# A change to a kernel

A Trainium2 kernel in Tile. Each change is traced through the code before it is run; then its result is given, and at the end why.

## The inputs

From the reference program:

~~~python
kernel_name = 'mk_cond_seq_d4_seqx_r4_2796f5'
~~~

The reference program's inputs, by name, type and shape:

~~~text
x: float32 [4, 512, 288]
cond_1152: float32 [4, 288]
L0_cond_w_adaln: float32 [288, 1728]
L0_cond_b_adaln: float32 [1728]
L0_cond_w_qkv: float32 [288, 864]
L0_cond_b_qkv: float32 [864]
L0_cond_w_proj: float32 [288, 288]
L0_cond_b_proj: float32 [288]
L0_cond_w_gate: float32 [288, 4]
L0_cond_w1: float32 [4, 288, 1152]
L0_cond_b1: float32 [4, 1152]
L0_cond_w2: float32 [4, 1152, 288]
L0_cond_b2: float32 [4, 288]
L1_cond_W_qkv: float32 [288, 864]
L1_cond_b_qkv: float32 [864]
L1_cond_W_proj: float32 [288, 288]
L1_cond_b_proj: float32 [288]
L1_cond_W_fc1: float32 [288, 1152]
L1_cond_b_fc1: float32 [1152]
L1_cond_W_fc2: float32 [1152, 288]
L1_cond_b_fc2: float32 [288]
L1_cond_W_ada: float32 [288, 1728]
L1_cond_b_ada: float32 [1728]
L2_cond_qkv_w: float32 [288, 864]
L2_cond_qkv_b: float32 [864]
L2_cond_proj_w: float32 [288, 288]
L2_cond_proj_b: float32 [288]
L2_cond_fc1_w: float32 [288, 1152]
L2_cond_fc1_b: float32 [1152]
L2_cond_fc2_w: float32 [1152, 288]
L2_cond_fc2_b: float32 [288]
L2_cond_ada_w: float32 [288, 1728]
L2_cond_ada_b: float32 [1728]
L3_cond_qkv_w: float32 [288, 864]
L3_cond_qkv_b: float32 [864]
L3_cond_out_w: float32 [288, 288]
L3_cond_out_b: float32 [288]
L3_cond_w1: float32 [288, 1152]
L3_cond_b1: float32 [1152]
L3_cond_w2: float32 [1152, 288]
L3_cond_b2: float32 [288]
L3_cond_ada_w: float32 [288, 1728]
L3_cond_ada_b: float32 [1728]
~~~

## The kernel

This version passes the check below. Parts that the changes do not touch are left out, as marked.

~~~python
from contextlib import ExitStack
import numpy as np
import concourse.bass as bass
import concourse.tile as tile
from concourse import mybir
from concourse._compat import with_exitstack
from concourse.masks import make_identity
F32 = mybir.dt.float32
AF = mybir.ActivationFunctionType
ALU = mybir.AluOpType
AX = mybir.AxisListType
B, S, C = 4, 512, 288
NH, HD = 16, 18
NE = 4
FF = 4 * C
P = 128
KP = 96
NK = C // KP
HP = 32
HG = P // HP
NG = NH // HG
NT = B * S // P
TB = S // P
NF = FF // P
NL = 4
EPS = 1e-6
ONE = HD
SCALE = HD**-0.5
OVER_HEADS = 2
KF = 2
RC = C - KF * P
NR = 3
CX = KF * P + NR * RC
HO = HD + 1
UQ = 2 * HG * HO
NQ = NG * UQ
NQB = -(-NQ // P)
LEAD = 6
N_UNITS = B * NG
N_STEPS = N_UNITS * TB
ATT_GAPS = 2 * (LEAD + N_STEPS + 1)
MLP_GAPS = 2 * NF
# ... lines 43 to 49 stand in the diff
@with_exitstack
def tile_dit_blocks(ctx: ExitStack, tc: tile.TileContext, x_in, cond_t, sel_den, sel_b, w_gate, layers, out):
    nc = tc.nc
    const = ctx.enter_context(tc.tile_pool(name="const", bufs=1))
    wpool = ctx.enter_context(tc.tile_pool(name="wpool", bufs=1))
    work = ctx.enter_context(tc.tile_pool(name="work", bufs=2))
    small = ctx.enter_context(tc.tile_pool(name="small", bufs=2))
    psum = ctx.enter_context(tc.tile_pool(name="psum", bufs=1, space=bass.MemoryType.PSUM))
    dram = ctx.enter_context(tc.tile_pool(name="dram", bufs=2, space=bass.MemoryType.DRAM))
    ctx.enter_context(tc.manual_schedule())
    banks = psum.tile([P, 8, 512], F32, name="banks")
    n_layers = len(layers)
    flow = {"now": 0, "turn": 0, "others": (6, 7), "credit": 0.0, "rate": 0.0}
    chain, beside = [], []
    ready = {}
    products, lanes, loads, spreads = [], [], [], []
    open_product, open_lane, open_load, open_spread = [], [], [], []
    WAIT = "wait"
    BANK = "bank"
    def mark(key, delay=1):
        ready[key] = flow["now"] + delay
    def other():
        flow["turn"] += 1
        free = flow["others"]
        return banks[:, free[flow["turn"] % len(free)], :]
    def task(where, due, reads, gen):
        where.append((due, reads, gen))
        where.sort(key=lambda item: item[0])
    def take(where, late_only):
        for i, (due, reads, gen) in enumerate(where):
            if late_only and due > flow["now"]:
                return None
            if all(ready.get(key, 1 << 30) <= flow["now"] for key in reads):
                return where.pop(i)
        return None
    def fill(where, started, us):
        while True:
            if not started:
                item = take(where, us <= 0)
                if item is None:
                    return
                started.append(item)
            if us <= 0 and started[0][0] > flow["now"]:
# ... lines 93 to 95 left out
            except StopIteration:
                started.pop()
                continue
            if took is WAIT:
                return
            us -= took
    def gap(us):
        flow["now"] += 1
        before = flow["turn"]
        wanted = any(item[1] for item in chain)
        fill(products, open_product, 0.0 if wanted else us)
        used = flow["turn"] != before or bool(open_product)
        fill(lanes, open_lane, 0.7)
        fill(loads, open_load, 1000.0)
        fill(spreads, open_spread, 1000.0)
        if chain or beside:
            close()
            follow(used)
    def follow(used):
        flow["credit"] = min(flow["credit"] + flow["rate"], 3.0)
        bank = [not used]
        def piece(item):
# ... lines 118 to 122 left out
            if cost is None:
                (chain if item in chain else beside).remove(item)
                return False
            if cost is BANK:
                item[1] = True
                return piece(item)
            if cost is WAIT:
                return False
            flow["credit"] -= cost
# ... lines 132 to 135 left out
        for item in list(beside):
            while flow["credit"] > 0 and piece(item):
                pass
        for item in list(chain):
            while flow["credit"] > 0 and piece(item):
                pass
    def rebase(start):
        for key in ready:
            ready[key] += start - flow["now"]
        flow["now"] = start
    def close():
        while open_product:
            if next(open_product[0][2], None) is None:
                open_product.pop()
    silu_c = const.tile([P, KF + 1, B], F32, name="silu_c")
    nc.sync.dma_start(silu_c[:, :KF, :], cond_t[: KF * P, :].rearrange("(k p) b -> p k b", p=P))
    nc.sync.dma_start(silu_c[:RC, KF, :], cond_t[KF * P :, :])
# ... lines 153 to 157 left out
    ones = const.tile([P, P], F32, name="ones")
    nc.gpsimd.memset(ones, 1.0)
# ... lines 160 to 162 left out
    spreads_of = [const.tile([P, 2, S], F32, name=f"qk{i}") for i in range(4)]
# ... lines 164 to 169 left out
    nc.scalar.activation(silu_c[:RC, KF], silu_c[:RC, KF], AF.Silu)
    w_att = {l: {} for l in range(n_layers)}
    def load_attention(l):
        w, t = layers[l], w_att[l]
        wqk = wpool.tile([P, NK, NQ + C], F32, tag="wqk", name=f"wqk{l}")
        if l == OVER_HEADS:
# ... lines 176 to 178 left out
        else:
            src = w["wqk"].rearrange("(k p) s (h d) -> p k s h d", p=KP, d=HP)
            bias = w["bqk"].rearrange("(o j d) s g -> o s g j d", o=1, d=HP)
            t["wqk"] = wqk[:, :, :NQ]
            wv = t["wv"] = wqk[:, :, NQ:]
            for g in range(NG):
                for s in range(2):
                    at = slice(g * UQ + s * HG * HO, g * UQ + (s + 1) * HG * HO)
# ... lines 187 to 191 left out
                    nc.sync.dma_start(
                        wqk[KP : KP + 1, NK - 1, at].rearrange("p (j d) -> p j d", d=HO), bias[:, s, g, :, :HO]
# ... lines 194 to 199 left out
    def load_projection(l):
# ... lines 201 to 203 left out
        if l == OVER_HEADS:
# ... lines 205 to 217 left out
    w_mlp = {}
# ... lines 219 to 224 left out
    def load_mlp(l, e):
# ... lines 226 to 228 left out
        for i in range(NF // 3):
            full = wpool.tile([P, KF, f], F32, tag="w1", bufs=4, name=f"w1_{l}_{e}_{i}")
# ... lines 231 to 235 left out
            w2 = wpool.tile([P, 3, C], F32, tag="w2", bufs=4, name=f"w2_{l}_{e}_{i}")
            nc.sync.dma_start(w2, w["w2"][e, cols, :].rearrange("(n p) c -> p n c", p=P))
            t["w2"].append(w2)
            if i == 1:
                t["b1"] = wpool.tile([P, NF], F32, tag="b1", bufs=2, name=f"b1_{l}_{e}")
                nc.sync.dma_start(t["b1"], w["b1"][e])
                t["b2"] = wpool.tile([P, C], F32, tag="b2", bufs=1, name=f"b2_{l}_{e}")
# ... lines 243 to 245 left out
    mods, gates, rows_of, w_mod = {}, {}, {}, {}
# ... lines 247 to 254 left out
        at = slice(kinds.start * C, kinds.stop * C)
# ... lines 256 to 291 left out
    def modulation(l, half, kinds=range(3)):
# ... lines 293 to 319 left out
    def gating(l, half):
        row = rows_of[l, half]
        gate = gates[l, half] = wpool.tile([P, B, C], F32, tag=f"gate{half}", name=f"gate_{l}_{half}")
        at = slice(2 * HP, 2 * HP + B)
# ... lines 324 to 340 left out
    xh, ht = {}, {}
    held = []
    def norm(l, half, b):
# ... lines 344 to 367 left out
        for t in range(TB):
            to = xh[key][:, t, :C]
# ... lines 370 to 396 left out
    def chunks(l, half, b):
        key = (l, half, b)
        mod = mods[l, half]
        if half == 0:
            ht[key] = work.tile([P, NK, S], F32, tag="ht", bufs=2, name=f"ht_{l}_{half}_{b}")
        else:
            ht[key] = work.tile([P, NK, S], F32, tag="hm", bufs=4, name=f"ht_{l}_{half}_{b}")
        for k in range(NK):
# ... lines 405 to 408 left out
            to = other()
# ... lines 410 to 419 left out
    def add_gated(t0, n, pp, gate, name):
        b = t0 // TB
        upd = work.tile([P, 2, C], F32, tag="upd", bufs=2, name=f"upd_{name}")
        nc.vector.tensor_tensor(upd[:, :n, :], pp, gate[:, b : b + 1, :].to_broadcast([P, n, C]), ALU.mult)
        nc.gpsimd.tensor_tensor(x[:, t0 : t0 + n, :], x[:, t0 : t0 + n, :], upd[:, :n, :], ALU.add)
    def heads(va):
        return va[:, :, : NH * HO].rearrange("p t (h d) -> p t h d", d=HO)
    def attention(l, start):
# ... lines 428 to 475 left out
        def spread(u):
            b, g = divmod(u, NG)
            t = qk[u] = spreads_of[u % 4]
            for j in range(HG):
                for s in range(2):
                    at = g * UQ + (s * HG + j) * HO
                    end = at + HO
                    to = j * HP
                    while at < end:
                        m, r = divmod(at, P)
                        n = min(end - at, P - r)
                        nc.sync.dma_start(t[to : to + n, s, :], packed[b, m][r : r + n, :])
                        at, to = at + n, to + n
# ... lines 489 to 492 left out
        def score(to, u, c, of, j):
            r = slice(j * HP, (j + 1) * HP)
            nc.tensor.matmul(to, qk[u][r, of, c * P : (c + 1) * P], qk[u][r, 1 - of, :], start=True, stop=True)
        def max_bank():
            ring[0] = (ring[0] + 1) % 3
            return banks[:, ring[0], :]
        def only_maxima(step):
            u, c = divmod(step + LEAD, TB)
            pm = []
            for j in range(HG):
                ring[0] = (ring[0] + 1) % 5
                pm.append(banks[:, ring[0], :])
# ... lines 505 to 509 left out
        def only_weights(step):
            u, c = divmod(step, TB)
            pairs = [banks[:, 3:5, :], banks[:, 0:2, :]]
            for j in range(HG):
                score(pairs[j // 2][:, j % 2, :], u, c, 1, j)
            for i in range(2):
                e = work.tile([P, 2, S], F32, tag="ex", bufs=4, name=f"ex_{l}_{step}_{i}")
                nc.scalar.activation(e, pairs[i], AF.Exp)
                ex[step, i] = e
            if c == TB - 1:
                mark(("qk free", l, u), 0)
        def scores(step, half):
# ... lines 522 to 527 left out
            if weights:
# ... lines 529 to 531 left out
                e = work.tile([P, 2, S], F32, tag="ex", bufs=4, name=f"ex_{l}_{step}_{half}")
                nc.scalar.activation(e, WEIGHTS, AF.Exp)
                ex[step, 1 - half] = e
                if half == 1 and wc == TB - 1:
                    mark(("qk free", l, wu), 0)
# ... lines 537 to 542 left out
        def set_maxima(u):
            pm = other()
            for c in range(TB):
                nc.tensor.transpose(pm[:HG, c * P : (c + 1) * P], mxs[u % 2][:, c], ident)
            t = work.tile([P, S], F32, tag="qc", bufs=3, name=f"maxima_{l}_{u}")
            nc.scalar.copy(t[:HG, :], pm[:HG, :])
            for j in range(HG):
                nc.sync.dma_start(qk[u][j * HP + ONE : j * HP + ONE + 1, 0, :], t[j : j + 1, :])
            yield 0.5
        def sum_values(step):
# ... lines 553 to 556 left out
            for j in range(HG):
                at = (g * HG + j) * HO
                nc.tensor.matmul(
                    SUMS[j * HP : (j + 1) * HP, :], vas[0][:, c, at : at + HP], ex[step, j // 2][:, j % 2, :],
                    start=c == 0, stop=c == TB - 1,
                )
            if g == NG - 1:
                mark(("values free", l, b, c), 0)
            if c == TB - 1:
                done[u] = work.tile([P, S], F32, tag="ot", bufs=7, name=f"ot_{l}_{u}")
                nc.scalar.copy(done[u], SUMS)
                mark(("sums", l, u))
        def denominators(u):
            pd = other()
# ... lines 571 to 576 left out
            rec[u] = work.tile([P, TB, HG, HP], F32, tag="rows", bufs=1, name=f"rec_{l}_{u}")
            nc.gpsimd.tensor_copy(rec[u], r1.to_broadcast([P, TB, HG, HP]))
            mark(("reciprocals", l, u), 2)
            yield 0.5
        def normalise(u):
            pd = other()
# ... lines 583 to 589 left out
        def project(b, t):
            pp = other()[:, :C]
# ... lines 592 to 597 left out
            add_gated(b * TB + t, 1, pp.unsqueeze(1), gates[l, 0], f"a_{l}_{b}_{t}")
# ... lines 599 to 601 left out
        def steps(inside=None, tail=None):
            flow["others"] = (6, 7)
            for step in range(-LEAD, N_STEPS + 1):
                if tail is not None and step == N_STEPS - LEAD:
                    tail()
                if step < 0:
                    only_maxima(step)
                    gap(1.5)
                    gap(1.5)
                elif step + LEAD >= N_STEPS:
# ... lines 612 to 614 left out
                    gap(PACE[0])
                    gap(PACE[1])
                else:
                    scores(step, 0)
                    sum_values(step - 1)
                    if inside is not None and step == inside[0]:
                        now = flow["now"]
                        close()
                        flow["others"] = (7,)
                        inside[1]()
                        close()
                        flow["others"] = (6, 7)
                        rebase(now)
                    gap(PACE[0])
                    scores(step, 1)
                    gap(PACE[1])
            close()
        def ring_of(b, m):
            m, b = (m - 2, b) if m >= 2 else (m - 2 + NQB, b - 1)
            if b < 0:
                return None
            return b * NG + min(NG - 1, ((m + 1) * P - 1) // UQ)
        prev = l - 1
        idle = [] if l == 0 else [("over heads", prev)] if prev == OVER_HEADS else [("values free", prev, B - 1, TB - 1)]
        task(lanes, at_step(-LEAD) - 20, idle, constants())
        if l > 0:
            task(loads, at_step(-LEAD) - 20, [("first products", prev, B - 1), ("all spread", prev)], load_attention(l))
            task(loads, at_step(-LEAD) - 20, [("x", prev, 1, B - 1)], load_projection(l))
        task(lanes, at_step(-LEAD) - 20, [("loaded", l)], scale_queries(l))
        for b in range(B):
            s0 = b * NG * TB
            last = s0 + NG * TB
            task(lanes, at_step(s0 - LEAD - 6), [("x", l, 0, b)] + ([("scattered", B - 1)] if l == 1 else []), norm(l, 0, b))
            free = [("first products", l, b - 2)] if b >= 2 else []
            task(products, at_step(s0 - LEAD - 4), [("xh", l, 0, b), ("mod", l, 0)] + free, chunks(l, 0, b))
            for t in range(TB):
                free = ("va", l) if b == 0 else ("values free", l, b - 1, t)
                task(products, at_step(s0 + t - 1), [("ht", l, 0, b), ("weights", l), free], values(b, t))
                task(
                    products, at_step(last if b + 1 == B else last + (7 if l == 0 else 11) + t),
                    [("outputs", l, b * NG + g) for g in range(NG)] + [("gate", l, 0), ("projection", l)], project(b, t),
                )
            for m in range(NQB):
                free = [("spread", l, ring_of(b, m))] if ring_of(b, m) is not None else idle
                due = at_step(s0 + (m * P // UQ) * TB - LEAD - (3 if m else 4))
                task(products, due, [("ht", l, 0, b), ("weights", l)] + free, queries_keys(b, m))
            for g in range(NG):
                u, s = b * NG + g, s0 + g * TB
                free = [("qk free", l, u - 4)] if u >= 4 else idle
                blocks = range(g * UQ // P, -(-(g + 1) * UQ // P))
                task(
                    spreads, at_step(s - LEAD - 2), [("packed", l, b, m) for m in blocks] + free + ["cleared"], spread(u)
                )
                task(products, at_step(s + TB - LEAD + 1), [("maxima", l, u)], set_maxima(u))
                task(products, at_step(s + TB + 3), [("sums", l, u)], denominators(u))
                task(products, at_step(s + TB + 5), [("reciprocals", l, u)], normalise(u))
        return steps
# ... lines 672 to 684 stand in the diff
                    to, h[:n, k, t * P : (t + 1) * P], w["wqkv"][:n, k, s * C : (s + 1) * C],
                    start=k == 0, stop=k == NK - 1,
                )
            if s == 1:
                qkv[i] = spreads_of[i % 4].rearrange("p s f -> p (s f)")[:, : 2 * C].rearrange(
                    "p (s h d) -> p s h d", s=2, d=HD
                )
            if s:
                nc.scalar.activation(
                    qkv[i][:, s - 1].rearrange("p h d -> p (h d)"), to, AF.Copy, scale=SCALE if s == 1 else 1.0
                )
        def weigh(i, g):
            hs = slice(g * GH, (g + 1) * GH)
            if g == 0:
                sc[i] = work.tile([P, NH, NH], F32, tag="hs", bufs=3, name=f"hs_{l}_{i}")
# ... lines 700 to 706 stand in the diff
            nc.vector.tensor_reduce(sc[i][:, hs, :], prod, AX.X, ALU.add)
        def shift(i):
            top = small.tile([P, NH, 1], F32, tag="ht1", name=f"ht1_{l}_{i}")
            nc.vector.tensor_reduce(top, sc[i], AX.X, ALU.max)
            nc.vector.tensor_tensor(sc[i], sc[i], top.to_broadcast([P, NH, NH]), ALU.subtract)
        def weighted(i, g):
            hs = slice(g * GH, (g + 1) * GH)
            prod = work.tile([P, GH, HD, NH], F32, tag="ex", bufs=4, name=f"pv_{l}_{i}_{g}")
            nc.gpsimd.tensor_tensor(
                prod,
                sc[i][:, hs, :].unsqueeze(2).to_broadcast([P, GH, HD, NH]),
                qkv[i][:, 1].rearrange("p h d -> p d h").unsqueeze(1).to_broadcast([P, GH, HD, NH]),
                ALU.mult,
            )
            pv[i, g] = prod
        def summed(i, g):
            hs = slice(g * GH, (g + 1) * GH)
            if g == 0:
                o[i] = work.tile([P, NH, HD], F32, tag="ho", bufs=2, name=f"ho_{l}_{i}")
            nc.vector.tensor_reduce(o[i][:, hs, :], pv.pop((i, g)), AX.X, ALU.add)
        def finish(i):
            b, t = tiles[i]
            if t == 0:
                scratch[b] = dram.tile([NH, S, HD], F32, tag="scratch", name=f"scratch_{l}_{b}")
            den = small.tile([P, NH, 1], F32, tag="hd1", name=f"hd1_{l}_{i}")
            nc.vector.tensor_reduce(den, sc[i], AX.X, ALU.add)
            nc.vector.reciprocal(den, den)
            nc.gpsimd.tensor_tensor(o[i], o[i], den.to_broadcast([P, NH, HD]), ALU.mult)
            nc.sync.dma_start(scratch[b][:, t * P : (t + 1) * P, :].rearrange("h t d -> t h d"), o[i])
        def read(b):
            rows = work.tile([P, TB, C + 1], F32, tag="rows", bufs=1, name=f"rows_{l}_{b}")
# ... lines 738 to 743 left out
        def turned(b, k):
            if k == 0:
                rt[b] = work.tile([P, NK, S], F32, tag="ht", bufs=2, name=f"rt_{l}_{b}")
            n = KP + (1 if k == NK - 1 else 0)
            to = other()
            for t in range(TB):
                nc.tensor.transpose(to[:n, t * P : (t + 1) * P], xh["rows", b][:, t, k * KP : k * KP + n], ident)
            nc.scalar.copy(rt[b][:n, k, :], to[:n, :])
        def project(b, t):
            pp = other()[:, :C]
# ... lines 754 to 758 left out
            upd = work.tile([P, 2, C], F32, tag="upd", bufs=2, name=f"upd_a_{l}_{b}_{t}")
            nc.scalar.copy(upd[:, 0, :], pp)
            nc.gpsimd.tensor_tensor(upd[:, 0, :], upd[:, 0, :], gates[l, 0][:, b, :], ALU.mult)
            nc.gpsimd.tensor_tensor(x[:, b * TB + t, :], x[:, b * TB + t, :], upd[:, 0, :], ALU.add)
        def until(*keys):
            while any(ready.get(key, 1 << 30) > flow["now"] for key in keys):
                yield WAIT
        def turn_normed(half, b):
            yield from until(("mod", l, half), ("xh", l, half, b))
            turn = chunks(l, half, b)
            for k in range(NK):
                yield BANK
                next(turn)
                yield -0.9
        def before(b):
            yield from until(("x", l, 0, b))
            if b >= 2:
                yield from until(("first products", l, b - 2))
            yield from norm(l, 0, b)
            yield from turn_normed(0, b)
        def after(b):
# ... lines 780 to 783 left out
                yield WAIT
            yield from until(("gate", l, 0), ("projection", l))
            for k in range(NK):
                yield BANK
                turned(b, k)
                yield -0.9
            for t in range(TB):
                yield BANK
                project(b, t)
                yield -1.5
            mark(("x", l, 1, b), 0)
            yield 0.0
            yield from norm(l, 1, b)
            yield from turn_normed(1, b)
        def stream():
# ... lines 799 to 805 stand in the diff
            yield from until(("values free", l - 1, B - 1, TB - 1))
            del ready["cleared"]
            for i in range(n + 2):
                for g in range(4):
# ... lines 810 to 826 stand in the diff
                        for j in (i - 1, i):
                            nc.scalar.activation(sc[j], sc[j], AF.Exp)
                    yield 1.0
                if i % TB == 0 and 2 <= i // TB + 1 < B:
                    beside.append([before(i // TB + 1), False])
                for g in range(4):
                    if i >= 2:
                        summed(i - 2, g)
                    if 1 <= i <= n:
                        weighted(i - 1, g)
                    yield 1.4 if i >= 2 else 0.0
                if i >= 2:
                    finish(i - 2)
                    if (i - 2) % TB == TB - 1:
                        beside.append([after((i - 2) // TB), False])
# ... lines 842 to 847 left out
    ROWS = N_BLOCKS * BT
# ... lines 849 to 858 left out
    count_up = const.tile([P, N_BLOCKS], F32, name="count_up")
    firsts = const.tile([P, N_BLOCKS], F32, name="firsts")
    seen, opened, beyond, tail = (const.tile([P, NE], F32, name=n) for n in ("seen", "opened", "beyond", "tail"))
    n_open = const.tile([P, 1], F32, name="n_open")
    expert_of = const.tile([P, N_BLOCKS], F32, name="expert_of")
    early = const.tile([P, N_BLOCKS], F32, name="early")
    lists = [const.tile([1, N_BLOCKS], mybir.dt.int32, name=f"list{i}") for i in range(2)]
# ... lines 866 to 869 left out
    def order_after(inst, others):
        for o in others:
# ... lines 872 to 880 left out
    def expert_constants():
# ... lines 882 to 892 left out
        for t, step in ((steps_of, BT), (count_up, 1), (firsts, BT)):
# ... lines 894 to 900 left out
    def clear_memory():
        zeros = work.tile([P, NK * S], F32, tag="hm", bufs=4, name="zeros")
        nc.gpsimd.memset(zeros, 0.0)
        for name, mem in (("x_mem", x_mem), ("y_mem", y_mem)):
            flat = mem.rearrange("r c -> (r c)").rearrange("(p f) -> p f", p=P)
            n = ROWS * C // P
            for at in range(0, n, NK * S):
                m = min(NK * S, n - at)
# ... lines 909 to 912 left out
    def logits(b):
        key = (0, 1, b)
        h = work.tile([P, NK, S], F32, tag="hm", bufs=4, name=f"hl_{b}")
        for k in range(KF + 1):
            n = P if k < KF else RC
            to = other()
            for t in range(TB):
                nc.tensor.transpose(to[:n, t * P : (t + 1) * P], xh[key][:, t, k * P : k * P + n], ident)
            nc.scalar.copy(h[:n, k, :], to[:n, :])
            yield 0.5
        pl = other()
        for k in range(KF + 1):
            n = P if k < KF else RC
# ... lines 926 to 928 left out
        lt = work.tile([P, S], F32, tag="qc", bufs=3, name=f"lt_{b}")[:NE, :]
        nc.scalar.copy(lt, pl[:NE, :])
        yield 0.86
        pl = other()
# ... lines 933 to 937 left out
    def tiny(shape, tag):
        n = int(np.prod(shape))
        if tag not in arena_at:
            n = max(n, NE * N_BLOCKS) if tag.startswith("taken") else n
            if arena_used[0] + n > arena_used[1]:
                arenas.append(
                    work.tile([P, NH, NH], F32, tag="hs", bufs=3, name=f"arena{len(arenas)}").rearrange("p a b -> p (a b)")
                )
                arena_used[:] = [0, NH * NH]
# ... lines 947 to 953 left out
        sizes = dict(zip(dims, shape))
        return t.rearrange(f"p ({' '.join(dims)}) -> p {' '.join(dims)}", **sizes)
    def choose(b):
        l = lg[:, b * TB : (b + 1) * TB, :]
        shape = [P, TB, NE, NE]
        more, same = tiny(shape[1:], "taken"), tiny(shape[1:], "taken2")
        theirs, mine = l.unsqueeze(2).to_broadcast(shape), l.unsqueeze(3).to_broadcast(shape)
# ... lines 961 to 963 left out
        nc.vector.tensor_tensor(same, same, lower.unsqueeze(1).to_broadcast(shape), ALU.mult)
# ... lines 965 to 978 left out
    def count_before(b):
        before_me = tiny([P], "before_me")
        both = blocks["both", b].rearrange("p t e -> p (t e)")
        pc = other()
        n = TB * NE
        nc.tensor.matmul(pc[:, :n], before_me, both, start=True, stop=False)
        for k in range(1, TB):
            nc.tensor.matmul(pc[:, k * NE : n], ones, both[:, : n - k * NE], start=False, stop=k == TB - 1)
        nc.tensor.matmul(pc[:, n : 2 * n], ones, both, start=True, stop=True)
# ... lines 988 to 991 left out
    def place(b):
        counts = blocks.pop(("counts", b))
        ts = slice(b * TB, (b + 1) * TB)
        V = nc.vector
        def by_tile(t):
            return t.unsqueeze(1).to_broadcast([P, TB, NE])
        total, new, first, end = (tiny([NE], n) for n in ("total", "new", "first", "end"))
# ... lines 999 to 1015 left out
        at, open_at = tiny([TB, NE], "at"), tiny([TB, NE], "open_at")
# ... lines 1017 to 1022 left out
        sel, of = tiny([2, TB, NE], "sel"), tiny([2, TB], "of")
# ... lines 1024 to 1096 left out
    def listing(last):
# ... lines 1098 to 1103 left out
        def square(name):
            return work.tile([P, 2, C], F32, tag="upd", bufs=2, name=f"{name}_{last}")[one].rearrange(
# ... lines 1106 to 1111 left out
        here, pos, sq = row("here"), row("pos"), square("sq")
# ... lines 1113 to 1174 left out
    def load_third(n):
# ... lines 1176 to 1179 left out
        w1 = wpool.tile([P, KF, f], F32, tag="w1", bufs=4, name=f"w1_b{i}_{j}")
        nc.sync.dma_start(w1, w["w1"][e, : KF * P, cols].rearrange("o (k p) f -> p (o k) f", p=P))
        if j == 0:
            rest = load_rest(w["w1"][e, KF * P :, :], f"b{i}")
            b1 = wpool.tile([P, NF], F32, tag="b1", bufs=2, name=f"b1_b{i}")
            nc.sync.dma_start(b1, w["b1"][e].rearrange("o p f -> p (o f)"))
            thirds[i] = (rest, b1)
        w2 = wpool.tile([P, 3, C], F32, tag="w2", bufs=4, name=f"w2_b{i}_{j}")
# ... lines 1188 to 1191 left out
    def load_b2(i):
        b2 = wpool.tile([P, C], F32, tag="b2", name=f"b2_b{i}")
# ... lines 1194 to 1196 left out
    def turn_block(i):
# ... lines 1198 to 1202 left out
        to = other()
# ... lines 1204 to 1208 left out
        to = other()
# ... lines 1210 to 1215 left out
    def expert_block(i):
        PY, UP = 0, 2
        US = 0.5
# ... lines 1219 to 1221 left out
        def up(g, fs):
            wait_for(("third", 3 * i + g))
            rest, b1 = thirds[i][:2]
            w1 = thirds[i, g][0]
            for j in range(3):
                for k in range(KF):
                    nc.tensor.matmul(
                        banks[:, UP + j, :BT], w1[:, k, j * P : (j + 1) * P], hx[i][:, k, :], start=k == 0, stop=False
                    )
                gap(US)
            for j in range(3):
                r = slice(j * RC, (j + 1) * RC)
                nc.tensor.matmul(banks[:, UP + j, :BT], rest[r, g, :], hx[i][r, KF, :], start=False, stop=True)
            if g == 2:
                mark(("block read", i), 0)
            hid = []
            for j, f in enumerate(fs):
                t = work.tile([P, S], F32, tag="ot", bufs=7, name=f"hid_b{i}_{f}")[:, :BT]
                nc.scalar.activation(t, banks[:, UP + j, :BT], AF.Gelu_apprx_tanh, bias=b1[:, f : f + 1])
                hid.append(t)
            return hid
        def down(g, fs, hid):
            w2 = thirds[i, g][1]
            for j, f in enumerate(fs):
                for t in range(2):
                    nc.tensor.matmul(
                        banks[:, PY + t, :C], hid[j][:, t * P : (t + 1) * P], w2[:, j, :], start=f == 0, stop=f == NF - 1
                    )
                if f < NF - 1:
                    gap(US)
            mark(("third free", 3 * i + g), 0)
            if g == 2:
                y = blocks["y", i] = work.tile([P, 2, C], F32, tag="upd", bufs=2, name=f"y_b{i}")
                nc.vector.tensor_tensor(
                    y, banks[:, PY : PY + 2, :C], blocks.pop(("b2", i)).unsqueeze(1).to_broadcast([P, 2, C]), ALU.add
                )
                mark(("block out", i))
                gap(US)
        wait_for(("turned", i))
        for g, fs in enumerate(TRIOS):
            hid = up(g, fs)
            if pending_down:
                pending_down.pop()()
            pending_down.append(lambda g=g, fs=fs, hid=hid: down(g, fs, hid))
    def store_block(i):
        d = nc.sync.dma_start(
            y_mem[bass.ds(block_at[i][0] * BT, BT), :].rearrange("(p t) c -> p t c", t=2), blocks.pop(("y", i))
        )
        unordered(d, "y_mem", stores[-1:])
        stores.append(d)
        mark(("stored", i), 6)
        yield 0.0
    def gather(b):
        for h in range(2):
            room = work.tile([P, NK, S], F32, tag="hm", bufs=4, name=f"outs_{b}_{h}").rearrange("p k s -> p (k s)")
# ... lines 1277 to 1288 left out
    def combine(b):
        for h in range(2):
            y = blocks.pop(("outs", b, h))
# ... lines 1292 to 1299 left out
            nc.gpsimd.tensor_tensor(
                y[:, :, 0, :], y[:, :, 0, :], gates[0, 1][:, b : b + 1, :].to_broadcast([P, 2, C]), ALU.mult
# ... lines 1302 to 1305 left out
    def experts(base, start):
        task(lanes, base + 6, [], expert_constants())
        task(loads, base + 10, [("x", 0, 0, B - 1)], clear_memory())
        for b in range(B):
            due = base + 2 * (LEAD + (b + 1) * NG * TB + 14)
            easy = 80 if b < B - 1 else 0
            task(products, due - 12, [("mod", 0, 1)] + ([("xh", 0, 1, b - 1)] if b else []), token_modulation(b))
            task(lanes, due, [("x", 0, 1, b), ("token mod", b)] + ([("scattered", b - 1)] if b else []), norm(0, 1, b))
            task(products, due + 4, [("xh", 0, 1, b)], logits(b))
            task(lanes, due + easy + 8, [("logits", b), "expert constants"], choose(b))
            task(products, due + 10, [("chosen", b)], count_before(b))
# ... lines 1317 to 1321 left out
            end = start + DONE[b] * MLP_GAPS
            task(lanes, end + 8, [("stored", DONE[b] - 1)], gather(b))
            task(lanes, end + 18, [("outs", b), ("shares", b), ("gate", 0, 1)], combine(b))
        for i in range(N_BLOCKS):
            at = start + i * MLP_GAPS
            keys = [("list", int(i >= EARLY)), ("scattered", B - 1 if i >= EARLY else HALF)]
            if i:
                keys.append(("block", i - 1))
            if i >= 2:
                keys.append(("block read", i - 2))
# ... lines 1332 to 1334 left out
            task(loads, at - MLP_GAPS, keys, load())
            task(products, at - 6, [("tokens", i)], turn_block(i))
            task(loads, at + 2, [("block", i)] + ([("block out", i - 1)] if i else []), load_b2(i))
            task(loads, at + MLP_GAPS + 4, [("block out", i)], store_block(i))
            for j in range(3):
                n = 3 * i + j
                keys = [("block", i)]
                if n:
                    keys.append(("third", n - 1))
                if n >= 4:
                    keys.append(("third free", n - 4))
                task(loads, at + 6 * j - MLP_GAPS, keys, load_third(n))
    pending_down = []
    def mlp(l, e, b, groups, hook=None, home="ot"):
        h, w, gate = ht[l, 1, b], w_mlp[l, e], gates[l, 1]
        func = AF.Gelu if l == 2 else AF.Gelu_apprx_tanh
        US = 0.5
        def up(fs):
            for j, f in enumerate(fs):
                full = w["w1"][f // 3][0]
                for k in range(KF):
                    nc.tensor.matmul(
                        banks[:, 4 + j, :], full[:, k, (f % 3) * P : (f % 3 + 1) * P], h[:, k, :],
                        start=k == 0, stop=False,
                    )
                gap(US)
            hid = []
            for j, f in enumerate(fs):
                r = slice((f % 3) * RC, (f % 3 + 1) * RC)
                nc.tensor.matmul(banks[:, 4 + j, :], w["w1"][f // 3][1][r, :], h[r, KF, :], start=False, stop=True)
            if home == "hm":
                room = work.tile([P, NK, S], F32, tag="hm", bufs=4, name=f"hid_{l}_{e}_{b}_{fs[0]}")
            for j, f in enumerate(fs):
                if home == "hm":
                    t = room[:, j, :]
                else:
                    t = work.tile([P, S], F32, tag="ot", bufs=7, name=f"hid_{l}_{e}_{b}_{f}")
                nc.scalar.activation(t, banks[:, 4 + j, :], func, bias=w["b1"][:, f : f + 1])
                hid.append(t)
            return hid
        def down(fs, hid):
            if fs[0] == 0:
                for t in range(TB):
                    r = slice(t * HP, t * HP + 1)
                    nc.tensor.matmul(banks[:, t, :C], ones[r, :], w["b2"][r, :], start=True, stop=False)
            for f, hf in zip(fs, hid):
                for t in range(TB):
                    nc.tensor.matmul(
                        banks[:, t, :C], hf[:, t * P : (t + 1) * P], w["w2"][f // 3][:, f % 3, :],
                        start=False, stop=f == NF - 1,
                    )
                if f < NF - 1:
                    gap(US)
            if hook is not None and fs[-1] % 3 == 2:
                hook(fs[-1] // 3)
            if fs[-1] == NF - 1:
                for i in range(TB // 2):
                    t0 = b * TB + 2 * i
                    add_gated(t0, 2, banks[:, 2 * i : 2 * i + 2, :C], gate, f"m_{l}_{e}_{b}_{i}")
                    if l == n_layers - 1:
                        nc.sync.dma_start(
                            out[t0 * P : (t0 + 2) * P, :].rearrange("(t p) c -> p t c", p=P), x[:, t0 : t0 + 2, :]
                        )
                mark(("x", l + 1, 0, b))
                gap(US)
        for fs in groups:
            hid = up(fs)
# ... lines 1402 to 1414 stand in the diff
            x[:, b * TB : (b + 1) * TB, :], x_in[b * S : (b + 1) * S, :].rearrange("(t p) c -> p t c", p=P)
        )
        mark(("x", 0, 0, b), 0)
        if b == 0:
            list(load_attention(0))
            for kind in range(3):
                nc.sync.dma_start(selb[kind * HP : kind * HP + B], sel_b)
            load_modulation(0, 0, range(2, 3))
    list(load_projection(0))
    nc.sync.dma_start(wg[:, :KF, :], w_gate[: KF * P, :].rearrange("(k p) e -> p k e", p=P))
    nc.sync.dma_start(wg[:RC, KF, :], w_gate[KF * P :, :])
    steps = {}
    for l in range(n_layers):
        if l == OVER_HEADS:
            base = starts["mlp", l - 1]
            first = base - 70
        else:
            base = starts["attention", l]
            first = base - 60 if l else -100
            steps[l] = attention(l, base)
        if l == 0:
            task(products, -100, [], modulation(l, 0, range(2)))
            task(products, base, [("mod", l, 0)], gate_product(l, 0))
        else:
            task(products, first, [("ada", l, 0, 3), ("gate", l - 1, 0)], modulation(l, 0))
        before = [("x", l - 1, 1, B - 1)] if l else []
        task(products, base + 20, [("gate row", l, 0)] + before, gating(l, 0))
        before = [("gate", l - 1, 1)] if l else []
        if l == 1:
            before.append(("token mod", B - 1))
        task(products, base + 40, [("ada", l, 1, 3)] + before, modulation(l, 1))
        before = [("x", l, 0, B - 1)] if l else []
        task(products, base + 60, [("gate row", l, 1)] + before, gating(l, 1))
        if l == OVER_HEADS:
            due = starts["attention", l - 1] + 2 * (LEAD + N_STEPS - 14)
            task(lanes, due, [("x", l, 0, 0), ("first MLP", l - 1)], norm(l, 0, 0))
            task(products, due + 6, [("xh", l, 0, 0), ("mod", l, 0), ("first products", l - 1, B - 2)], chunks(l, 0, 0))
            task(loads, base - 40, [("first products", l - 1, B - 1), ("all spread", l - 1)], load_attention(l))
            task(loads, base, [("x", l - 1, 1, B - 1)], load_projection(l))
            continue
        if l == 0:
            experts(base, starts["mlp", 0])
            continue
        for b in range(B):
            due = base + 2 * (LEAD + (b + 1) * NG * TB + 24)
            if l == OVER_HEADS - 1 and b == 0:
                due = base + 2 * (LEAD + NG * TB + 12)
            later = [("first MLP", l)] if l == OVER_HEADS - 1 and b else []
            task(lanes, due, [("x", l, 1, b)] + later, norm(l, 1, b))
            task(products, due + 4, [("xh", l, 1, b), ("mod", l, 1)], chunks(l, 1, b))
        task(loads, base, [("mlp", l - 1)], load_mlp(l, 0))
    flow["now"] = -1
    list(clear())
    while ready.get(("ht", 0, 0, 0), 1 << 30) > flow["now"]:
        gap(0.5)
    rebase(starts["attention", 0] - 12)
    for _ in range(12):
        gap(1.0)
    def lead_attention(l, **more):
        rebase(starts["attention", l])
        steps[l](**more)
        assert flow["now"] == starts["mlp", l]
        flow["others"] = (7,)
    def flush(l):
        while pending_down:
            pending_down.pop()()
        close()
        mark(("mlp", l), 0)
    def loader(l, e):
        tiles = load_mlp(l, e)
        next(tiles)
        return lambda i: next(tiles, None)
    lead_attention(0)
    flow["others"] = (5, 6, 7)
    for i in range(N_BLOCKS):
        expert_block(i)
    flush(0)
    def first_mlp():
        assert ready[("ht", 1, 1, 0)] <= flow["now"]
        mlp(1, 0, 0, TRIOS, home="hm")
        while pending_down:
            pending_down.pop()()
        mark(("first MLP", 1), 0)
    def begin_chain():
        flow["others"] = (2, 7)
        flow["rate"] = 1.0
# ... lines 1501 to 1513 stand in the diff
    for b in range(B):
        mlp(3, 0, b, TRIOS)
    flush(3)
    assert not products and not lanes and not loads and not spreads
_NAMES = [
    dict(qkv="L0_cond_{}_qkv", proj="L0_cond_{}_proj", ada="L0_cond_{}_adaln", fc1="L0_cond_{}1", fc2="L0_cond_{}2"),
    dict(qkv="L1_cond_{W}_qkv", proj="L1_cond_{W}_proj", ada="L1_cond_{W}_ada", fc1="L1_cond_{W}_fc1", fc2="L1_cond_{W}_fc2"),
    dict(qkv="L2_cond_qkv_{}", proj="L2_cond_proj_{}", ada="L2_cond_ada_{}", fc1="L2_cond_fc1_{}", fc2="L2_cond_fc2_{}"),
    dict(qkv="L3_cond_qkv_{}", proj="L3_cond_out_{}", ada="L3_cond_ada_{}", fc1="L3_cond_{}1", fc2="L3_cond_{}2"),
]
def _lay_out(inputs):
    def get(l, part, which):
        pattern = _NAMES[l][part]
        if "{W}" in pattern:
            return np.asarray(inputs[pattern.replace("{W}", "W" if which == "w" else "b")])
        return np.asarray(inputs[pattern.format(which)])
    arrays = {
        "x": np.asarray(inputs["x"]).reshape(B * S, C),
# ... lines 1532 to 1534 left out
    sel_den = np.zeros((HG, HP, HG, HP), np.float32)
# ... lines 1536 to 1542 left out
    for l in range(NL):
        w, bias = get(l, "qkv", "w"), get(l, "qkv", "b")
        e = NE if l == 0 else 1
        arrays.update({
            f"{l}_wada": get(l, "ada", "w"),
            f"{l}_bada": get(l, "ada", "b").reshape(1, 6 * C),
            f"{l}_w1": get(l, "fc1", "w").reshape(e, C, FF),
            f"{l}_b1": get(l, "fc1", "b").reshape(e, NF, P).transpose(0, 2, 1),
            f"{l}_w2": get(l, "fc2", "w").reshape(e, FF, C),
            f"{l}_b2": get(l, "fc2", "b").reshape(e, C),
        })
        if l == OVER_HEADS:
            arrays.update({
                f"{l}_wqkv": w,
                f"{l}_bqkv": bias.reshape(1, 3 * C),
                f"{l}_wp": get(l, "proj", "w"),
                f"{l}_bp": get(l, "proj", "b").reshape(1, C),
            })
            continue
        wqk = np.zeros((C, 2, NH, HP), np.float32)
        wqk[..., :HD] = w[:, : 2 * C].reshape(C, 2, NH, HD)
        bqk = np.zeros((2, NH, HP), np.float32)
        bqk[..., :HD] = bias[: 2 * C].reshape(2, NH, HD)
        bqk[1, :, ONE] = -1.0
        wp = np.zeros((NH, HP, C), np.float32)
        wp[:, :HD, :] = get(l, "proj", "w").reshape(NH, HD, C)
        wp[0, ONE, :] = get(l, "proj", "b")
        arrays.update({
            f"{l}_wqk": wqk.reshape(C, 2, NH * HP),
            f"{l}_bqk": bqk.reshape(2, NG, P).transpose(2, 0, 1),
            f"{l}_wv": w[:, 2 * C :],
            f"{l}_bv": bias[2 * C :].reshape(1, C),
            f"{l}_wp": wp.reshape(NH * HP, C),
# ... lines 1576 to 1584 left out
def kernel(**inputs):
# ... lines 1586 to 1593 left out
    out = nc.dram_tensor("out_x", (B * S, C), F32, kind="ExternalOutput").ap()
# ... lines 1595 to 1597 left out
    return r.results[0]["out_x"].reshape(B, S, C)
~~~

## The check

Each version is built for the chip and then run in the instruction-level simulator with its race detector on. The run must end, and the outputs must be finite and agree with the reference within bounds. A version can fail by a data race, a semaphore race, a deadlock, NaN or inf, wrong values, a read of memory that it has not written, or a refusal by the build. The simulator fills memory that was never written with NaN and refuses most reads of bytes that still belong to an earlier tile. Tile gives a tile its slot at its first write; tiles of one tag take their slots in the order in which the code first writes them, while other ready work may be reordered; a deadlock over slots is found when the kernel is built.

## Change 1, to the kernel above

~~~diff
--- before.py
+++ after.py
@@ -43,7 +43,7 @@
 BT = 2 * P
 N_BLOCKS = 2 * B * S // BT + NE - 1
 INSIDE = 48
-RATE = 2.1
+RATE = 1.1
 EARLY = 4
 TRIOS = [[0, 1, 2], [3, 4, 5], [6, 7, 8]]
 DUOS = [[0, 1], [2, 3], [4, 5], [6, 7], [8]]
@@ -672,13 +672,13 @@
     def attention_over_heads(l):
         w = w_att[l]
         GH = 4
-        QUERIES = banks[:, 6, :]
+        QUERIES = [banks[:, 6, :], banks[:, 5, :]]
         qkv, sc, pv, o, scratch, rt = {}, {}, {}, {}, {}, {}
         tiles = [(b, t) for b in range(B) for t in range(TB)]
         def kept(i, s):
             b, t = tiles[i]
             h = ht[l, 0, b]
-            to = QUERIES[:, :C] if s == 0 else other()[:, :C]
+            to = QUERIES[i % 2][:, :C] if s == 0 else other()[:, :C]
             for k in range(NK):
                 n = KP + (1 if k == NK - 1 else 0)
                 nc.tensor.matmul(
@@ -700,7 +700,7 @@
             prod = work.tile([P, GH, NH, HD], F32, tag="va", bufs=1, name=f"pq_{l}_{i}_{g}")
             nc.vector.tensor_tensor(
                 prod,
-                QUERIES[:, :C].rearrange("p (h d) -> p h d", d=HD)[:, hs, :].unsqueeze(2).to_broadcast([P, GH, NH, HD]),
+                QUERIES[i % 2][:, :C].rearrange("p (h d) -> p h d", d=HD)[:, hs, :].unsqueeze(2).to_broadcast([P, GH, NH, HD]),
                 qkv[i][:, 0].unsqueeze(1).to_broadcast([P, GH, NH, HD]),
                 ALU.mult,
             )
@@ -799,7 +799,8 @@
             n = len(tiles)
             yield from until(("loaded", l), ("ht", l, 0, 0))
             for s in (1, 2, 0):
-                yield BANK
+                if s:
+                    yield BANK
                 kept(0, s)
                 yield -1.5
             beside.append([before(1), False])
@@ -810,17 +811,14 @@
                     if i < n:
                         weigh(i, g)
                         yield 2.8
-                        if g in (1, 2) and i + 1 < n:
+                        if g > 0 and i + 1 < n:
                             yield from until(("ht", l, 0, (i + 1) // TB))
-                            yield BANK
-                            kept(i + 1, g)
+                            if g < 3:
+                                yield BANK
+                            kept(i + 1, g % 3)
                             yield -1.5
                 if i < n:
                     shift(i)
-                    if i + 1 < n:
-                        yield BANK
-                        kept(i + 1, 0)
-                        yield -1.5
                     if i % TB == TB - 2:
                         mark(("first products", l, i // TB), 1)
                     if i % 2:
@@ -1402,13 +1400,62 @@
             if pending_down:
                 pending_down.pop()()
             pending_down.append(lambda fs=fs, hid=hid: down(fs, hid))
+    def half_mlp(l, b, half, hook=None):
+        h, w, gate = ht[l, 1, b], w_mlp[l, 0], gates[l, 1]
+        func = AF.Gelu if l == 2 else AF.Gelu_apprx_tanh
+        PY, UP = 0, 2
+        US = 0.3
+        s = slice(half * BT, (half + 1) * BT)
+        def up(fs):
+            for j, f in enumerate(fs):
+                full = w["w1"][f // 3][0]
+                for k in range(KF):
+                    nc.tensor.matmul(
+                        banks[:, UP + j, :BT], full[:, k, (f % 3) * P : (f % 3 + 1) * P], h[:, k, s],
+                        start=k == 0, stop=False,
+                    )
+                gap(US)
+            for j, f in enumerate(fs):
+                r = slice((f % 3) * RC, (f % 3 + 1) * RC)
+                nc.tensor.matmul(banks[:, UP + j, :BT], w["w1"][f // 3][1][r, :], h[r, KF, s], start=False, stop=True)
+            hid = []
+            for j, f in enumerate(fs):
+                t = work.tile([P, S], F32, tag="ot", bufs=7, name=f"hid_{l}_{b}_{half}_{f}")[:, :BT]
+                nc.scalar.activation(t, banks[:, UP + j, :BT], func, bias=w["b1"][:, f : f + 1])
+                hid.append(t)
+            return hid
+        def down(fs, hid):
+            if fs[0] == 0:
+                for t in range(2):
+                    r = slice(t * HP, t * HP + 1)
+                    nc.tensor.matmul(banks[:, PY + t, :C], ones[r, :], w["b2"][r, :], start=True, stop=False)
+            for f, hf in zip(fs, hid):
+                for t in range(2):
+                    nc.tensor.matmul(
+                        banks[:, PY + t, :C], hf[:, t * P : (t + 1) * P], w["w2"][f // 3][:, f % 3, :],
+                        start=False, stop=f == NF - 1,
+                    )
+                if f < NF - 1:
+                    gap(US)
+                if hook is not None and f % 3 == 2:
+                    hook(f // 3)
+            if fs[-1] == NF - 1:
+                add_gated(b * TB + 2 * half, 2, banks[:, PY : PY + 2, :C], gate, f"m_{l}_{b}_{half}")
+                if half == 1:
+                    mark(("x", l + 1, 0, b))
+                gap(US)
+        for fs in DUOS:
+            hid = up(fs)
+            if pending_down:
+                pending_down.pop()()
+            pending_down.append(lambda fs=fs, hid=hid: down(fs, hid))
     starts, pos = {}, 200
     for l in range(n_layers):
         if l != OVER_HEADS:
             starts["attention", l] = pos
             pos += ATT_GAPS
         starts["mlp", l] = pos
-        pos += MLP_GAPS * (N_BLOCKS if l == 0 else B)
+        pos += MLP_GAPS * {0: N_BLOCKS, 1: 2 * (B - 1), 2: 2 * B}.get(l, B)
     load_modulation(0, 0, range(2))
     for b in range(B):
         nc.sync.dma_start(
@@ -1501,13 +1548,16 @@
         chain.append([attention_over_heads(OVER_HEADS), False])
     lead_attention(1, inside=(INSIDE, first_mlp), tail=begin_chain)
     flow["rate"] = RATE
+    flow["others"] = (4, 7)
     for b in range(1, B):
-        mlp(1, 0, b, DUOS, hook=loader(2, 0) if b == B - 1 else None)
+        for half in range(2):
+            half_mlp(1, b, half, hook=loader(2, 0) if (b, half) == (B - 1, 1) else None)
     flush(1)
     for b in range(B):
         while ready.get(("ht", 2, 1, b), 1 << 30) > flow["now"]:
             gap(0.5)
-        mlp(2, 0, b, DUOS)
+        for half in range(2):
+            half_mlp(2, b, half)
     flush(2)
     assert not chain and not beside
     lead_attention(3)
~~~

### Trace

1. Hunks in order.
 - `RATE` 2.1 to 1.1: credit per gap for the chain.
 - `QUERIES` becomes a list of banks 6 and 5. `kept` and `weigh` index it by `i % 2`.
 - `stream`: no `yield BANK` before `kept(0, 0)`. `kept(i + 1, 0)` moves from after `shift(i)` to g = 3.
 - New `half_mlp`: banks 0, 1 (PY) and 2, 3 (UP), tag "ot", and `add_gated`.
 - `starts`: gap lengths for layers 1 and 2.
 - Bottom: `others` becomes (4, 7). Layers 1 (b = 1..3) and 2 run `half_mlp` twice per b.

2. Does bank 5 collide with layer 1's attention? `begin_chain` is the `tail`, called at step N_STEPS - LEAD = 58, so the chain lives during the last attention steps. `only_weights` takes banks 3:5 and 0:2, `others` is (2, 7), and 6 is set aside, so 5 is probably `SUMS` (its definition is left out).
 - `SUMS` accumulates over c = 0..3 across steps. A `start=True` matmul of `kept(1, 0)` in between would clear written-bits over the whole bank, as the Trainium skill's PSUM page states, and wreck the sums.
 - `kept(1, 0)` is emitted in the loop over i. Before that loop stands `yield from until(("values free", l - 1, B - 1, TB - 1))`.
 - That key is marked in `sum_values` for g = 3, b = 3, c = 3, the last step. The mark comes after its matmuls, and `nc.scalar.copy(done[u], SUMS)` follows in the same call with no `gap` between.
 - So every bank 5 write of the chain is emitted after the last sum and its copy, and the tile's dependency tracking orders them. Before the loop, of the products that write a `QUERIES` bank only `kept(0, 0)` runs, in bank 6, as before.

3. Can an open product hold bank 6 or another bank when the chain writes without `BANK`? `gap` runs `close()` before `follow(used)` whenever a chain exists, so a half-run product ends first. A private bank needs no turn.

4. Order of the moved query product, by hand.
 - i = 0: `weigh(0, 0)`, then g = 1 `weigh` and `kept(1, 1)`, g = 2 `weigh` and `kept(1, 2)`, g = 3 `weigh(0, 3)` reading bank 6, then `kept(1, 3 % 3 = 0)` into bank 5.
 - i = 1: `weigh(1, 0)` reads bank 5, written before. At g = 3, `kept(2, 0)` writes bank 6, whose last reader `weigh(0, 3)` is long emitted.
 - i = 14: `kept(15, *)` as usual. i = 15: `i + 1 < n` is false, so none is emitted.
 - The mark `("first products", l, i // TB)` at i % 4 = 2 comes after the g loop, so all three products of the batch's last tile precede it. `qkv[i + 1]` is still made at g = 1, before any read.
 - `weigh` keeps one PSUM input and one SBUF input, which is legal on VectorE.

5. Bank map after the attention: PY 0, 1; UP 2, 3 (`DUOS` hold at most two); others 4, 7; queries 5, 6. It is disjoint. `mlp(1, 0, 0, TRIOS)`, which uses 0 to 6, runs at step 48, before step 58. `mlp(3, ...)` and attention 3 come after `assert not chain and not beside`, and `steps` resets `others` to (6, 7). Earlier contents of 0 to 4 are read by instructions already emitted.

6. `half_mlp` arithmetic.
 - s is 0:256 or 256:512 of h's 512 columns. Outputs are 256 and 288 fp32, each within a bank's 512.
 - Each UP bank opens with k = 0 `start=True` over `:BT` and closes with the rest rows. Each PY bank opens with the b2 row matmul (`start=True`), then adds f = 0..8, with `stop` at 8. One group is open per bank.
 - `hf[:, t * P : ...]` for t = 0, 1 stays within 256. Rows t * HP of `b2` are 0 and 32, a subset of those `mlp` reads.
 - `add_gated(b * TB + 2 * half, 2, ...)` covers tiles 4b, 4b+1, then 4b+2, 4b+3. `mark(("x", l + 1, 0, b))` waits for half 1, emitted after half 0's down.

7. Does a pending `down` cross halves safely? The last group [8] of half 0 is popped after `up([0, 1])` of half 1, which writes banks 2, 3 only. The b2 start matmul of half 1 comes a group later, after `add_gated` has read 0 and 1.

8. Gap counts: `up` gives 9, `down` 8 + 1, so 18 = MLP_GAPS per half. Layer 1: 6 × 18 = 108, matching `2 * (B - 1)`. Layer 2: 8 × 18 = 144, plus waiting gaps. `lead_attention` rebases first, so its assert counts attention gaps only.

9. The loader. Formerly the hook fired when `fs[-1] % 3 == 2`, groups [4, 5] and [8], two calls after the first `next`. It now fires at f = 2, 5, 8, three calls; `next(tiles, None)` absorbs a surplus one.
 - At f = 2 the i = 1 load takes b2 (bufs=1); its last readers, the b2 matmuls of (3, 1), are emitted. Layer 1 holds three of four w1 and w2 slots, so i = 0 takes the fourth and i = 1 needs third 0, whose `up` and `down` uses through f = 2 are emitted.
 - At f = 5 third 1 is likewise finished. All three thirds exist before `half_mlp(2, 0, 0)`.

10. Are the inputs there in time? `half_mlp(1, b, ...)` needs `ht[1, 1, b]`: b = 2 is now met at gap 36 instead of 18, b = 3 at 72 instead of 36. That is later, hence safer.

11. Can slots deadlock under the slower chain?
 - "hm": `ht_2_1_1` needs batch 1 of layer 1 finished, and `before(1)` waits on `("x", 2, 0, 1)`, marked after half 1.
 - "ot": two live groups of at most two tiles, as in `mlp` with `DUOS`, with the same gaps between allocations.
 - "ht" (bufs=2) is shared by `ht_2_0_b`, `rt_b` and layer 3's first tiles. `after` waits in a loop whose condition is left out, so its order cannot be replayed fully. `beside` runs in list order, and the gates are readiness keys, not gap numbers, so halving the rate alone breaks no printed key.

12. Can `while ready.get(("ht", 2, 1, b) ...) gap(0.5)` spin for ever? Each gap adds credit, and the chain's needs `("x", 2, 0, b)` are all marked by `flush(1)`. The end of `after(3)` and the stream have 36 more gaps before the assert.

13. Weighing: no fault follows from the printed lines. The riskiest new access is `kept(1, 0)` in bank 5, closed by the `until(("values free", ...))` line. The remaining risk is slot order in "ht" under the new pace. The forecast is that the version passes.

Verdict before the run: it passes the check (chance of passing: 77 in 100).

### Result

The version deadlocked.

~~~text
DeadlockException: Deadlock detected!
Tile rt_2_3_10034 (needed by I-10039, InstTensorCopy from kernel.py::751) is waiting for a slot of tag 'ht' of pool 'work' (bufs=2); all of that tag's slots are held by ht_3_0_0_9589, ht_3_0_1_10005.
If the tiles on a line above must be live at the same time, raise bufs= for their tag or give some of them another tag.
  line 1645, in kernel: with tile.TileContext(nc) as tc:
~~~

## Trying a fix

The message says that rt_2_3, layer 2's transposed attention rows for batch 3, needs one of the two "ht" slots while ht_3_0_0 and ht_3_0_1 hold both. Layer 3's `norm` and `chunks` tasks for batches 0 and 1 carry only the keys x, xh and mod. `half_mlp(2, 0, 1)` and `half_mlp(2, 1, 1)` mark those x keys, and gaps with idle products then emit both `chunks`. Their last readers, layer 3's products, come after `after(3)`. `RATE = 1.1` set this off: the chain reaches `turned(3, 0)` only after both. A repair can order layer 3's "ht" tiles after the chain's. Gating `norm` also stops waiting layer-3 "xh" tiles from taking slots that `norm(2, 1, 3)` likely needs.

~~~diff
--- before.py
+++ after.py
@@ -645,5 +645,9 @@
             s0 = b * NG * TB
             last = s0 + NG * TB
-            task(lanes, at_step(s0 - LEAD - 6), [("x", l, 0, b)] + ([("scattered", B - 1)] if l == 1 else []), norm(l, 0, b))
+            drained = [("ht", prev, 1, B - 1)] if prev == OVER_HEADS else []
+            task(
+                lanes, at_step(s0 - LEAD - 6),
+                [("x", l, 0, b)] + ([("scattered", B - 1)] if l == 1 else []) + drained, norm(l, 0, b),
+            )
             free = [("first products", l, b - 2)] if b >= 2 else []
             task(products, at_step(s0 - LEAD - 4), [("xh", l, 0, b), ("mod", l, 0)] + free, chunks(l, 0, b))
~~~

The key ("ht", 2, 1, 3) is awaited before the last batch of layer 2, so `rt_2_3` is emitted before any layer-3 `norm`, and `chunks` follows through its xh key. Two halves, 36 gaps, remain for the first norm, chunks, queries and spreads, where `norm` is due 12 gaps before the attention. The risk is that this lead is too short, or that several ready norms crowd "xh"; layer 0 already starts with all four x keys marked. A pass is likely. Chance of passing: 77 in 100.

The patched version passed the check.

The run confirms that the key closes the slot cycle. Neither risk that the try named, a lead too short or norms crowding "xh", made the version fail, but the run does not show how much room is left, nor that `norm(2, 1, 3)` needed the "xh" slots. The figure of 12 gaps rests on the left-out `at_step`, and that layer 3's readers come after `after(3)` rests in part on left-out lines that mark ("over heads", 2). No run changes `RATE` alone, so that it set the fault off is inferred. The patched version was not run on a chip. The patch cures the fault for the check but adds more order than the "ht" slots need: layer 3's first norms lose their overlap with `after(3)`, including `norm(2, 1, 3)`. For batches 2 and 3 the x keys already come after that wait.

## Why change 1 failed

The slots of one tag go in emission order, so an old tile whose allocation comes after a new one can be starved when the new tile's readers stand behind the old one's work. A due gap gives no such order: `fill` may start a ready product early when no item of `chain` wants a bank. For layer 3, `free` is empty for `b < 2`.

The kernel before the change had no key here either; its pace likely protected it.

On a chip. The build stops while the instructions are being ordered, so no program exists and nothing reaches a chip.

On a chip. The build stops while the instructions are being ordered, so no program exists and nothing reaches a chip.

The trace in hindsight. Step 11 went wrong. It named the shared tag, "and layer 3's first tiles", then closed with "halving the rate alone breaks no printed key". The fault lay in a key that is missing: `free = [("first products", l, b - 2)] if b >= 2 else []` gives none for batches 0 and 1.

Step 12 used the marks of `x` only to show that the waiting loop ends; the same kind of marks, for layer 3, can release the early chunks in that loop and in the gaps of `half_mlp`. Its "36 more gaps" says nothing about slots. Step 13's "no fault follows from the printed lines" falls with step 11, although it rightly named slot order in "ht" as the remaining risk.

Step 10's "later, hence safer" looked only at layer 1's inputs. With less credit per gap, layer 3's products get more gaps before the chain's last tile allocation.

Step 8's counts, 18 per half, 108 and 144, hold, yet they were never set against the credit: 36 × 1.1 = 39.6 per batch against 18 × 2.1 = 37.8, so nearly the same credit is spread over twice the gaps.

To carry over. When a change alters the pace of one emission stream, list each pool tag it shares with another stream. Where the new tiles' readers wait for the old stream's work, either raise `bufs=` for the tag or give some of the tiles another tag, or let something in the emission order, such as a readiness key, keep the new tiles from taking every slot before the old tiles' last allocation; a due gap that `fill` may run ahead of does not do this.
